# A change to a kernel

A Trainium2 kernel in raw Bass. Each change is traced through the code before it is run; then its result is given, and at the end why.

## The inputs

From the reference program:

~~~python
kernel_name = 'mk_decoder_postln_d1_seqx_r2_2adac8'
~~~

The reference program's inputs, by name, type and shape:

~~~text
x: float32 [16, 224, 512]
ctx_1024: float32 [16, 750, 512]
L0_attn_ln_gamma: float32 [512]
L0_attn_ln_beta: float32 [512]
L0_attn_w_qkv: float32 [512, 3072]
L0_attn_w_out: float32 [1024, 512]
L0_attn_log_temp: float32 [1]
L0_xattn_Wq: float32 [512, 512]
L0_xattn_bq: float32 [512]
L0_xattn_Wk: float32 [512, 512]
L0_xattn_bk: float32 [512]
L0_xattn_Wv: float32 [512, 512]
L0_xattn_bv: float32 [512]
L0_xattn_We: float32 [512, 512]
L0_xattn_be: float32 [512]
L0_ffn_ln1_weight: float32 [512]
L0_ffn_ln1_bias: float32 [512]
L0_ffn_ln2_weight: float32 [512]
L0_ffn_ln2_bias: float32 [512]
L0_ffn_qkv_weight: float32 [768, 512]
L0_ffn_proj_weight: float32 [512, 512]
L0_ffn_router_weight: float32 [512, 8]
L0_ffn_moe_w1: float32 [8, 512, 1024]
L0_ffn_moe_w2: float32 [8, 1024, 512]
~~~

## The kernel

This version passes the check below. Parts that the changes do not touch are left out, as marked.

~~~python
import math
from contextlib import ExitStack, contextmanager
import concourse.bass as bass
from concourse import mybir
F32 = mybir.dt.float32
BF16 = mybir.dt.bfloat16
I32 = mybir.dt.int32
U32 = mybir.dt.uint32
I16 = mybir.dt.int16
I8 = mybir.dt.int8
ALU = mybir.AluOpType
ACT = mybir.ActivationFunctionType
AX = mybir.AxisListType
# ... lines 14 to 17 left out
P = 128
NB, NS, D = 16, 224, 512
T = NB * NS
TT = T // P
KC = D // P
H1, DH1 = 16, 64
IN1 = H1 * DH1
HALF = NS // 2
# ... lines 26 to 30 left out
LG = 4
FLOOR = -0.5 + 2.0 ** -17
AOFF = 129.0
LOW = 128.0
@contextmanager
def phase(nc, prefix, *names):
# ... lines 37 to 41 left out
            def _(pool):
                for s in sems:
                    pool.sem_clear(s)
# ... lines 45 to 59 left out
def decoder_kernel(nc, a, out):
    V, S, G, PE = nc.vector, nc.scalar, nc.gpsimd, nc.tensor
    ctx = ExitStack()
    with ctx:
# ... lines 64 to 69 left out
        def sb(name, shape, dt=F32, st=ctx, side="low"):
# ... lines 71 to 73 left out
            at = was if side == "low" else was - 4 * words
# ... lines 75 to 105 left out
        part = own("part_max", [P, 64])
# ... lines 107 to 114 left out
        with phase(nc, "const", "zero", "id", "ch") as (zero, idn, ch), nc.Block() as block:
            @block.gpsimd
            def _(pool):
                G.memset(ident[:, :], 0.0).then_inc(zero, 1)
                G.memset(ones[:, :], 1.0)
                pool.wait_ge(zero, 1)
                G.affine_select(out=ident[:, :], in_=ident[:, :], compare_op=ALU.not_equal, fill=1.0, base=0,
                                pattern=[[-1, P]], channel_multiplier=1).then_inc(idn, 1)
            @block.vector
            def _(dve):
                dve.wait_ge(idn, 1)
                V.tensor_copy(identb[:, :], ident[:, :])
                V.memset(sc[:, :], 0.0).then_inc(ch, 1)
                V.memset(part[:, :], 0.0)
                dve.wait_ge(ch, 1)
                V.memset(col("eps"), EPS)
        def scale_of(name, partials):
            with phase(nc, "sc" + name, "red", "all", "ch") as (red_done, all_done, chs), nc.Block() as block:
                @block.vector
                def _(dve):
                    V.tensor_reduce(red[:, 0:1], partials, axis=AX.X, op=ALU.max).then_inc(red_done, 1)
                    dve.wait_ge(all_done, 1)
                    pot_scale(nc, Chain(dve, chs), red[:, 1:2], col("s_" + name), col("i_" + name), t8)
                @block.gpsimd
                def _(pool):
                    pool.wait_ge(red_done, 1)
                    G.partition_all_reduce(red[:, 1:2], red[:, 0:1], P, RMAX).then_inc(all_done, 1)
        def absolute_scale(name, partials, unit):
            with phase(nc, "ab" + name, "red", "all", "ch") as (red_done, all_done, chs), nc.Block() as block:
                @block.vector
                def _(dve):
                    V.tensor_reduce(red[:, 0:1], partials, axis=AX.X, op=ALU.max).then_inc(red_done, 1)
# ... lines 147 to 154 left out
                def _(pool):
                    pool.wait_ge(red_done, 1)
                    G.partition_all_reduce(red[:, 1:2], red[:, 0:1], P, RMAX).then_inc(all_done, 1)
# ... lines 158 to 160 left out
                def _(dve):
                    ch = Chain(dve, chs)
                    ch.link(V.tensor_copy(col(name), factors[0]))
                    for f in factors[1:]:
                        ch.link(V.tensor_scalar(col(name), col(name), f, None, ALU.mult))
# ... lines 166 to 194 left out
                def _(dve):
                    statistics(dve, rows, stat, sts, chs, var_done, std_done)
                @block.scalar
                def _(act):
                    deviations(act, stat, var_done, std_done)
        def normalised(prefix, rows, stat, then=None, measured=False):
            per = 1 if then is None else 1 + then.steps
            with phase(nc, prefix, "st", "ch", "var", "std") as (sts, chs, var_done, std_done), nc.Block() as block:
                @block.vector
                def _(dve):
                    if not measured:
                        statistics(dve, rows, stat, sts, chs, var_done, std_done)
                    with dve.Fori(0, TT // LG) as i:
                        ch = Chain(dve, chs, i * per + (0 if measured else 6))
                        tiles = [rows[:, bass.ts(i * LG + q, 1), :].rearrange("p a d -> p (a d)") for q in range(LG)]
                        for q, tile in enumerate(tiles):
                            at = stat[:, bass.ts(i * LG + q, 1), :].rearrange("p a d -> p (a d)")
# ... lines 212 to 217 left out
                def _(act):
                    if not measured:
                        deviations(act, stat, var_done, std_done)
# ... lines 221 to 227 left out
        LX = ExitStack()
        X = sb("x_rows", [P, TT, D], F32, LX, "high")
        stat = sb("ln_stat", [P, TT, 8], F32, LX, "high")
        with ExitStack() as st:
# ... lines 232 to 234 left out
            lv = sb("levels", [P, 3 * IN1], I16, st)
            with phase(nc, "wl", "x", "w", "o", "g", "st", "ch", "var", "std") as (
                    x_in, w_in, o_in, g_in, sts, chs, var_done, std_done), nc.Block() as block:
                @block.sync
                def _(sp):
                    sp.dma_start(X[:, :, :], x_d.rearrange("(t p) d -> p t d", p=P)).then_inc(x_in, 16)
                    sp.dma_start(qkvw[:, :, :], a["L0_attn_w_qkv"].rearrange("(k p) n -> p k n", p=P)).then_inc(w_in, 16)
                    sp.dma_start(outw[:, :, :], a["L0_attn_w_out"].rearrange("(k p) n -> p k n", p=P)).then_inc(o_in, 16)
                    sp.dma_start(gb[:, 0, :], a["L0_attn_ln_gamma"].partition_broadcast(P)).then_inc(g_in, 16)
                    sp.dma_start(gb[:, 1, :], a["L0_attn_ln_beta"].partition_broadcast(P)).then_inc(g_in, 16)
                    sp.dma_start(col("temp_log"), a["L0_attn_log_temp"].partition_broadcast(P)).then_inc(g_in, 16)
                @block.scalar
                def _(act):
                    deviations(act, stat, var_done, std_done)
# ... lines 249 to 293 left out
        with ExitStack() as st:
# ... lines 295 to 306 left out
            with phase(nc, "hq", "ch", "hr", "tr", "pf") as (chs, h_ready, tr_ready, bank_free), nc.Block() as block:
                @block.vector
                def _(dve):
                    with dve.Fori(0, TT // 2) as pair:
                        i = pair * 2
                        for u in range(2):
                            ch = Chain(dve, chs, i + u)
                            dve.wait_ge(bank_free, i + u + 1)
                            ch.link(V.tensor_scalar(lv[:, u, :], X[:, bass.ts(i + u, 1), :].rearrange("p a d -> p (a d)"), col("i_h"), FLOOR, ALU.mult, ALU.add))
                            V.tensor_copy(hb[:, u, :], lv[:, u, :]).then_inc(h_ready, 1)
                @block.tensor
                def _(pe):
                    with pe.Fori(0, TT // 2) as pair:
                        i = pair * 2
                        for u in range(2):
                            pe.wait_ge(h_ready, i + u + 1)
                            for k in range(KC):
                                last = PE.transpose(psum[:, u, :].bitcast(BF16)[:, k * P:(k + 1) * P], hb[:, u, k * P:(k + 1) * P], identb[:, :])
                            last.then_inc(tr_ready, 1)
                @block.scalar
                def _(act):
                    act.sem_inc(bank_free, 2)
                    with act.Fori(0, TT // 2) as pair:
                        i = pair * 2
                        for u in range(2):
                            act.wait_ge(tr_ready, i + u + 1)
                            S.copy(hT[:, :, bass.ts(i + u, P)], psum[:, u, :].bitcast(BF16)[:, 0:D].rearrange("p (k n) -> p k n", k=KC)).then_inc(bank_free, 1)
# ... lines 334 to 343 left out
        with phase(nc, "qm", "mm", "fr") as (mm_done, bank_free), nc.Block() as block:
            @block.tensor
            def _(pe):
                with pe.Fori(0, NOC) as oc:
                    for g, (lo, hi) in enumerate(GROUPS):
                        pe.wait_ge(bank_free, oc * 2 + g + 1)
                        qkv_products(pe, oc, lo, hi).then_inc(mm_done, 1)
            @block.vector
            def _(dve):
                dve.sem_inc(bank_free, 2)
                with dve.Fori(0, NOC) as oc:
                    for g, (lo, hi) in enumerate(GROUPS):
                        dve.wait_ge(mm_done, oc * 2 + g + 1)
                        fence(dve)
                        V.tensor_reduce(part[:, bass.ds(oc * 2 + g, 1)], psum[:, lo:hi, :], axis=AX.XY, op=ALU.max,
                                        apply_absolute_value=True).then_inc(bank_free, 1)
# ... lines 360 to 363 left out
        with ExitStack() as st:
# ... lines 365 to 367 left out
                def _(pe):
                    with pe.Fori(0, 2 * IN1 // P) as oc:
                        for g, (lo, hi) in enumerate(GROUPS):
                            pe.wait_ge(bank_free, oc * 2 + g + 1)
                            qkv_products(pe, oc, lo, hi).then_inc(mm_done, 1)
# ... lines 373 to 384 left out
                def _(act):
                    act.sem_inc(lv_free, 2)
                    with act.Fori(0, 2 * IN1 // P) as oc:
                        for g, (lo, hi) in enumerate(GROUPS):
                            act.wait_ge(lv_ready, oc * 2 + g + 1)
                            S.copy(qk[:, bass.ts(oc, 1), lo * D:hi * D].rearrange("p a n -> p (a n)"),
                                   lv[:, g, 0:hi - lo, :].rearrange("p a n -> p (a n)")).then_inc(lv_free, 1)
            vlv = sb("v_levels", [HALF, 2, IN1], I16, st)
            vb = sb("v_ints", [HALF, 2, IN1], BF16, st)
            with phase(nc, "vq", "mm", "lv", "vr", "lf", "s0", "s1") as (mm_done, lv_ready, v_ready, lv_free, st0, st1), nc.Block() as block:
# ... lines 395 to 429 left out
                def _(sp):
# ... lines 431 to 435 left out
                    for s in stored:
                        sp.wait_ge(s, 16 * (NB + 1))
# ... lines 438 to 442 left out
        def dots(stage, u, hg):
            for j in range(HG):
                h = hg * HG + j
                at = slice(DH1 * (h % 2), DH1 * (h % 2) + DH1)
                for half in range(2):
                    last = PE.matmul(psum[0:HALF, 4 * (hg % 2) + j, half * NS:(half + 1) * NS],
                                     stage[at, u, h // 2, half * HALF:(half + 1) * HALF],
                                     stage[at, u, IN1 // P + h // 2, :], start=True, stop=True)
            return last
        def group_psum(hg):
            return psum[0:HALF, 4 * (hg % 2):4 * (hg % 2) + HG, 0:2 * NS]
        rsum = sb("row_sum", [HALF, NB, 2 * H1], F32, L1)
        stage = sb("qk_of_batch", [P, 2, 2 * IN1 // P, NS], BF16, QK, "high")
        with phase(nc, "dm", "g0", "g1", "us", "mm", "fr", "cl") as (staged0, staged1, used, mm_done, bank_free, cleared), nc.Block() as block:
            staged = (staged0, staged1)
            @block.sync
            def _(sp):
                with sp.Fori(0, NB // 2) as pair:
                    i = pair * 2
                    for u in range(2):
                        sp.wait_ge(used, i + u + 1)
                        fence(sp)
                        sp.dma_start(stage[:, u, :, :], qk[:, :, bass.ts(i + u, NS)]).then_inc(staged[u], 16)
            @block.tensor
            def _(pe):
                pe.sem_inc(used, 2)
                with pe.Fori(0, NB // 2) as pair:
# ... lines 470 to 478 left out
            def _(dve):
                V.memset(part[:, :], 0.0).then_inc(cleared, 1)
                dve.wait_ge(cleared, 1)
                dve.sem_inc(bank_free, 2)
                with dve.Fori(0, NB) as b:
                    for hg in range(NG):
                        dve.wait_ge(mm_done, b * NG + hg + 1)
                        fence(dve)
                        V.tensor_reduce(part[0:HALF, bass.ds(b * NG + hg, 1)], group_psum(hg), axis=AX.XY, op=ALU.max,
                                        apply_absolute_value=True).then_inc(bank_free, 1)
        products("dots_raw", [col("s_qkv"), col("s_qkv"), col("temp")])
        absolute_scale("d", part[:, 0:NB * NG], "dots_raw")
        with phase(nc, "nsd", "ch") as (chs,), nc.Block() as block:
            @block.vector
            def _(dve):
                ch = Chain(dve, chs)
                ch.link(V.tensor_scalar(col("minus_s_d"), col("s_d"), -1.0, None, ALU.mult))
                ch.link(V.tensor_scalar(col("minus_c_d"), col("c_d"), -1.0, None, ALU.mult))
                ch.link(V.tensor_scalar(col("below"), col("c_d"), -0.5, 0.5 - LOW, ALU.mult, ALU.add))
                ch.link(V.tensor_scalar(col("lowest"), col("s_d"), -LOW, None, ALU.mult))
        with ExitStack() as st:
            d8 = sb("dots_levels", [HALF, 2, H1, 2 * NS], I8, st)
# ... lines 501 to 503 left out
            rs_g = sb("row_sum_of_batch", [HALF, 2, 2 * H1], F32, st)
            junk = sb("exp_unused", [HALF, 2, 2 * HG, NS], BF16, st)
            with phase(nc, "dq", "g0", "g1", "us", "mm", "fr", "ch", "lv", "ac", "ex", "rs", "s0", "s1") as (
                    staged0, staged1, used, mm_done, bank_free, chs, lv_ready, group_read, exp_done, sum_kept, st0, st1), nc.Block() as block:
# ... lines 508 to 510 left out
                def _(pe):
                    pe.sem_inc(used, 2)
                    with pe.Fori(0, NB // 2) as pair:
# ... lines 514 to 522 left out
                def _(dve):
                    dve.sem_inc(bank_free, 2)
                    with dve.Fori(0, NB // 2) as pair:
                        i = pair * 2
                        for u in range(2):
                            dve.wait_ge(stored[u], pair * 16 + 16)
                            for hg in range(NG):
# ... lines 530 to 533 left out
                                dve.wait_ge(exp_done, n + 1)
                                raw = group_psum(hg).rearrange("p h (a n) -> p h a n", a=2)
                                ch.link(V.tensor_reduce(rmf[:, g, :], raw, axis=AX.X, op=ALU.max))
# ... lines 537 to 539 left out
                                ch.link(V.scalar_tensor_tensor(
                                    d8[:, u, hg * HG:(hg + 1) * HG, :].rearrange("p h (a n) -> p h a n", a=2), raw, col("minus_c_d")[0:HALF],
                                    top_g[:, g, :].rearrange("p (h a) -> p h a", a=2).unsqueeze(3).broadcast_to([HALF, HG, 2, NS]),
# ... lines 543 to 546 left out
                def _(act):
                    act.sem_inc(exp_done, 2)
                    with act.Fori(0, NB // 2) as pair:
                        i = pair * 2
                        for u in range(2):
                            for hg in range(NG):
                                n = (i + u) * NG + hg
                                act.wait_ge(lv_ready, n + 1)
                                act.wait_ge(exp_done, n + 1)
                                for j in range(2 * HG):
                                    h = hg * HG + j // 2
                                    last = S.activation(junk[:, hg % 2, j, :], d8[:, u, h, (j % 2) * NS:(j % 2 + 1) * NS], ACT.Exp,
                                                        bias=col("lowest")[0:HALF], scale=col("minus_s_d")[0:HALF],
                                                        accum_out=rs_g[:, u, 2 * HG * hg + j:2 * HG * hg + j + 1])
                                last.then_inc(exp_done, 1)
                            act.wait_ge(exp_done, (i + u + 1) * NG + 2)
                            S.copy(rsum[:, bass.ts(i + u, 1), :].rearrange("p a n -> p (a n)"), rs_g[:, u, :]).then_inc(sum_kept, 1)
                @block.sync
                def _(sp):
                    def stage_in(b, u):
                        sp.wait_ge(used, b + 1)
                        fence(sp)
                        sp.dma_start(stage[:, u, :, :], qk[:, :, bass.ts(b, NS)]).then_inc(staged[u], 16)
                    def store(b, u):
                        sp.wait_ge(lv_ready, b * NG + NG)
                        fence(sp)
                        sp.dma_start(d_d[bass.ds(b, 1)].rearrange("a p n -> p (a n)"),
                                     d8[:, u, :, :].rearrange("p h n -> p (h n)")).then_inc(stored[u], 16)
                    for s in stored:
                        sp.sem_inc(s, 16)
                    for u in range(2):
                        stage_in(u, u)
                    with sp.Fori(0, NB // 2 - 1) as pair:
                        for u in range(2):
                            store(pair * 2 + u, u)
                            stage_in(pair * 2 + (u + 2), u)
                    for u in range(2):
                        store(NB - 2 + u, u)
                    for s in stored:
                        sp.wait_ge(s, 8 * NB + 16)
        QK.close()
        ra = sb("inverse_sum_in_levels", [HALF, NB, 2 * H1], F32, L1)
        with phase(nc, "ra", "ch") as (chs,), nc.Block() as block:
            @block.vector
            def _(dve):
                ch = Chain(dve, chs)
                ch.link(V.reciprocal(ra[:, :, :], rsum[:, :, :]))
                ch.link(V.memset(part[:, :], 0.0))
                ch.link(V.tensor_reduce(part[0:HALF, 0:1], ra[:, :, :], axis=AX.XY, op=ALU.max))
        scale_of("a", part[:, 0:1])
        with phase(nc, "rb", "ch") as (chs,), nc.Block() as block:
            @block.vector
            def _(dve):
                V.tensor_scalar(ra[:, :, :], ra[:, :, :], col("i_a")[0:HALF], None, ALU.mult)
# ... lines 601 to 606 stand in the diff
            ra_b = sb("inverse_sum_of_batch", [HALF, 2, 2 * H1], F32, st)
            e = sb("exps", [HALF, 2, 2, 2 * NS], F32, st)
            ab = sb("attn_levels", [HALF, 2, 2, 2 * NS], BF16, st)
            aT = sb("attn_levels_T", [HALF, 2, 2, 2 * NS], BF16, st)
            NP = H1 // 2
            KEEP = 3
            def loop1(eng, body):
                body(0, 0, True)
                body(1, 1, False)
                with eng.Fori(0, NB // 2 - 1) as pair:
                    for u in range(2):
                        body(pair * 2 + (u + 2), u, False)
            def moved_psum(pr):
# ... lines 620 to 627 stand in the diff
                @block.sync
                def _(sp):
                    with sp.Fori(0, NB // 2) as pair:
                        for u in range(2):
                            b = pair * 2 + u
                            sp.wait_ge(exp_done, b * NP + NP)
                            sp.wait_ge(pv_done, b * NP + NP)
                            fence(sp)
# ... lines 636 to 641 stand in the diff
                        n = b * NP + pr
                        act.wait_ge(pv_done, n + 1 + 2 * NP)
                        S.copy(oT[:, pr, bass.ts(b, NS)], psum[:, 4 + pr % 4, 0:NS]).then_inc(kept, 1)
                    def body(b, u, first):
                        act.wait_ge(loaded[u], load_count(b, u))
                        for pr in range(NP):
                            n = b * NP + pr
                            act.wait_ge(a_ready, n + 1)
                            S.activation(e[:, pr % 2, :, :], d8[:, u, 2 * pr:2 * pr + 2, :], ACT.Exp, bias=col("lowest")[0:HALF],
                                         scale=col("minus_s_d")[0:HALF]).then_inc(exp_done, 1)
                            if not (first and pr < KEEP):
                                keep(b if pr >= KEEP else b - 1, (pr - KEEP) % NP)
                    act.sem_inc(kept, 4)
                    act.sem_inc(exp_done, 2 * NP)
                    loop1(act, body)
                    for pr in range(NP - KEEP, NP):
                        keep(NB - 1, pr)
                @block.vector
                def _(dve):
                    def move(b, pr):
                        n = b * NP + pr
                        dve.wait_ge(tr_ready, n + 1)
                        dve.wait_ge(pv_done, n + 2 * NP - 1)
                        V.tensor_scalar(moved_to(pr), moved_psum(pr), col("minus_aoff")[0:HALF], None, ALU.add).then_inc(aT_ready, 1)
                    def body(b, u, first):
                        fence(dve)
                        V.tensor_copy(ra_b[:, u, :], ra[:, bass.ts(b, 1), :].rearrange("p a n -> p (a n)")).then_inc(small, 1)
                        dve.wait_ge(small, b + 1)
                        for pr in range(NP):
                            n = b * NP + pr
                            dve.wait_ge(exp_done, n + 1 + 2 * NP)
                            if not (first and pr < 2):
                                dve.wait_ge(tr_ready, n - 1)
                            for j in range(4):
                                last = V.tensor_scalar(ab[:, pr % 2, j // 2, (j % 2) * NS:(j % 2 + 1) * NS],
                                                       e[:, pr % 2, j // 2, (j % 2) * NS:(j % 2 + 1) * NS],
                                                       ra_b[:, u, 4 * pr + j:4 * pr + j + 1], AOFF - 0.5 + 2.0 ** -15,
                                                       ALU.mult, ALU.add)
                            last.then_inc(a_ready, 1)
                            if not (first and pr < 1):
                                move(b if pr >= 1 else b - 1, (pr - 1) % NP)
                    dve.sem_inc(a_ready, 2)
                    loop1(dve, body)
                    move(NB - 1, NP - 1)
                @block.tensor
                def _(pe):
                    def values(b, u, pr):
                        n = b * NP + pr
                        pe.wait_ge(aT_ready, n + 1)
                        pe.wait_ge(kept, n + 1)
                        for j in range(2):
                            h = 2 * pr + j
                            for mt in range(2):
                                last = PE.matmul(psum[DH1 * j:DH1 * j + DH1, 4 + pr % 4, 0:NS], vb[:, u, mt, h * DH1:(h + 1) * DH1],
                                                 aT[:, pr % 2, j, mt * NS:(mt + 1) * NS], start=(mt == 0), stop=(mt == 1))
                        last.then_inc(pv_done, 1)
                    def body(b, u, first):
                        pe.wait_ge(loaded[u], load_count(b, u))
                        for pr in range(NP):
                            n = b * NP + pr
                            pe.wait_ge(a_ready, n + 3)
                            if not (first and pr < 2):
                                pe.wait_ge(aT_ready, n - 1)
                            for j in range(2):
                                for mt in range(2):
                                    for half in range(2):
                                        at = j * 2 * NS + mt * NS + half * HALF
                                        last = PE.transpose(psum[0:HALF, pr % 2, :].bitcast(BF16)[:, at:at + HALF],
                                                            ab[:, pr % 2, j, half * NS + mt * HALF:half * NS + (mt + 1) * HALF],
                                                            identb[0:HALF, 0:HALF])
                            last.then_inc(tr_ready, 1)
                            if not (first and pr < 1):
                                values(b if pr >= 1 else b - 1, u if pr >= 1 else 1 - u, (pr - 1) % NP)
# ... lines 715 to 727 stand in the diff
            with phase(nc, "oq", "ch") as (chs,), nc.Block() as block:
                @block.vector
                def _(dve):
                    ch = Chain(dve, chs)
                    for k in range(IN1 // P):
                        ch.link(V.tensor_scalar(lv[:, :], oT[:, k, :], col("off_o"), col("c_o"), ALU.add, ALU.mult))
                        ch.link(V.tensor_copy(oq[:, k, :], lv[:, :]))
        OT.close()
        with ExitStack() as st:
            Y = sb("attn_rows", [P, TT, D], F32, st, "high")
            X = sb("x_rows", [P, TT, D], F32, st)
            stat = sb("ln_stat", [P, TT, 8], F32, st)
            ylv = sb("y_levels", [P, LG, D], I16, st)
            with phase(nc, "ow", "x", "mm", "kp") as (x_in, mm_done, kept), nc.Block() as block:
                @block.sync
                def _(sp):
                    sp.dma_start(X[:, :, :], x_d.rearrange("(t p) d -> p t d", p=P)).then_inc(x_in, 16)
                    sp.wait_ge(x_in, 16)
                @block.tensor
                def _(pe):
                    with pe.Fori(0, TT // 2) as pair:
                        i = pair * 2
                        for u in range(2):
                            pe.wait_ge(kept, i + u + 1)
                            for k in range(IN1 // P):
                                last = PE.matmul(psum[:, u, :], oq[:, k, bass.ts(i + u, P)], outw_q[:, k, :],
                                                 start=(k == 0), stop=(k == IN1 // P - 1))
                            last.then_inc(mm_done, 1)
                @block.scalar
                def _(act):
                    act.sem_inc(kept, 2)
                    with act.Fori(0, TT // 2) as pair:
                        i = pair * 2
                        for u in range(2):
                            act.wait_ge(mm_done, i + u + 1)
                            S.copy(Y[:, bass.ts(i + u, 1), :].rearrange("p a d -> p (a d)"), psum[:, u, :]).then_inc(kept, 1)
                @block.vector
                def _(dve):
                    with dve.Fori(0, TT) as i:
                        dve.wait_ge(kept, i + 3)
                        fence(dve)
                        V.tensor_reduce(part[:, bass.ts(i, 1)], Y[:, bass.ts(i, 1), :].rearrange("p a d -> p (a d)"), axis=AX.X,
                                        op=ALU.max, apply_absolute_value=True)
            products("y_raw", [col("s_o"), col("s_wout")])
            absolute_scale("y", part[:, 0:TT], "y_raw")
            with phase(nc, "yx", "ch") as (chs,), nc.Block() as block:
                @block.vector
                def _(dve):
                    with dve.Fori(0, TT // LG) as i:
                        ch = Chain(dve, chs, i * 2)
                        for q in range(LG):
                            y = Y[:, bass.ts(i * LG + q, 1), :].rearrange("p a d -> p (a d)")
# ... lines 780 to 782 left out
                        for q in range(LG):
                            x = X[:, bass.ts(i * LG + q, 1), :].rearrange("p a d -> p (a d)")
                            done = V.scalar_tensor_tensor(x, ylv[:, q, :], col("s_y"), x, ALU.mult, ALU.add)
                        ch.link(done)
            normalised("na", X, stat)
            with phase(nc, "xo", "x") as (x_out,), nc.Block() as block:
                @block.sync
                def _(sp):
                    sp.dma_start(x1_d.rearrange("(t p) d -> p t d", p=P), X[:, :, :]).then_inc(x_out, 16)
                    sp.wait_ge(x_out, 16)
# ... lines 793 to 799 left out
        HIGH_Q, REST_Q, HIGH2_Q, MAX_Q = (slice(DH2 * i, DH2 * i + n) for i, n in enumerate((DH2, DH2, DH2, GH)))
# ... lines 801 to 804 left out
        ctxT_h, ctxT_l = (own("ctx_T_" + n, [P, KC, NK], F32R, L2) for n in ("high", "rest"))
        x1T_h, x1T_l = (own("x1_T_" + n, [P, KC, NS], F32R, L2) for n in ("high", "rest"))
        kst = own("k_stacks", [3 * DH2 + GH, 2, GH, NK], F32R, L2)
        qst = own("q_stacks", [3 * DH2 + GH, 2, GH, NS], F32R, L2)
# ... lines 809 to 816 left out
        av = sb("values_and_inverse_sums", [P, 2, NS], F32, L2)
        o2T = sb("out_T", [P, NG2, NS], F32, L2)
# ... lines 819 to 823 left out
        with ExitStack() as st:
            W = {n: sb(f"W{n}", [P, KC, D], F32, st) for n in "qkv"}
            with phase(nc, "w2", "w", "h") as (w_in, high), nc.Block() as block:
# ... lines 827 to 837 left out
                def _(act):
                    act.wait_ge(w_in, 16 * 8)
                    for n in "qkv":
                        S.copy(Wh[n][:, :, :], W[n][:, :, :]).then_inc(high, 1)
                @block.vector
                def _(dve):
                    for r in range(2):
                        for j in range(GH):
                            V.tensor_copy(kst[ONE_K, r, j, :], ident[0:GH, j:j + 1].broadcast_to([GH, NK]))
                    for i, n in enumerate("qkv"):
                        dve.wait_ge(high, i + 1)
                        V.tensor_tensor(Wl[n][:, :, :], W[n][:, :, :], Wh[n][:, :, :].bitcast(F32), ALU.subtract)
        ctx_r = sb("ctx_rows", [MC, MT, D], F32, L2)
        prob = sb("exps_by_key", [MC, STAGES, GH, 2, NS], F32, L2)
        with phase(nc, "x2", "c", "x0", "x1", "ctr", "umm", "uhi", "ure", "vmv", "kmm", "khi", "kre", "ktw", "mmm", "mfr", "tmm", "nmx", "smm", "ex",
                   "avm", "avr", "ord", "pch", "dch", "omm", "ofr", "st") as (
                ctx_in, x_in0, x_in1, ctx_read, u_mm, u_high, u_rest, v_moved, kq_mm, kq_high, kq_rest, kq_twice, m_mm, m_free, t_mm, nmx_ready,
                s_mm, exp_done, av_mm, av_read, o_ready, pch, dch, o_mm, o_read, r2_out), nc.Block() as block:
            x_in = (x_in0, x_in1)
            def loop(eng, first, body):
                first()
                with eng.Fori(0, NB // 2 - 1) as pair:
                    for u in range(2):
                        body(pair * 2 + u, u, False)
                body(NB - 2, 0, False)
                body(NB - 1, 1, True)
# ... lines 864 to 871 left out
            def unit_places(k, ctx_to, x_to):
                if k < MT:
                    places = [(ctx_to[:, :, k * MC:(k + 1) * MC], slice(0, MC))]
                    if k == MT - 1:
                        places.append((ctx_to[:, :, NCTX:NK], slice(MC - 2, MC)))
                    return places
                return [(x_to[:, :, (k - MT) * HALF:(k - MT + 1) * HALF], slice(0, HALF))]
# ... lines 879 to 896 left out
            def _(sp):
                def load(b, u):
# ... lines 899 to 903 left out
                    sp.dma_start(x1_r[:, u, :, :], x1_d[bass.ts(b, NS), :].rearrange("(t p) d -> p t d", p=HALF)).then_inc(x_in[u], 16)
                def body(b, u, last):
                    if not last:
                        load(b + 1, 1 - u)
                    sp.wait_ge(o_read, 2 * b + 4)
                    fence(sp)
                    sp.dma_start(r2_d[bass.ts(b, NS), :].rearrange("(t p) d -> p t d", p=HALF), y2[:, :, :]).then_inc(r2_out, 16)
# ... lines 911 to 913 left out
                sp.wait_ge(r2_out, 16 * (NB + 1))
# ... lines 915 to 939 left out
            def _(pe):
# ... lines 941 to 982 left out
                def row_max(b, u, g, r, last):
# ... lines 984 to 986 left out
                    pe.wait_ge(exp_done, n * (STEPS_V * GH))
# ... lines 988 to 1011 left out
                def scores(b, g, r, t, heads):
                    n = b * NG2 + g
                    for j in heads:
                        i = t * GH + j
                        if i >= 2:
                            pe.wait_ge(exp_done, n * (STEPS_V * GH) + i - 1)
# ... lines 1018 to 1021 left out
                def values(b, u, g, t):
                    n = b * NG2 + g
                    pe.wait_ge(exp_done, n * (STEPS_V * GH) + (t + 1) * GH)
# ... lines 1025 to 1069 left out
            def _(act):
# ... lines 1071 to 1082 left out
                def body(b, u, last):
                    for g in range(NG2):
# ... lines 1085 to 1088 left out
                        for t in range(STEPS_V):
                            act.wait_ge(av_mm, n * STEPS_V + t + 1)
                            for j in range(GH):
                                i = t * GH + j
                                act.wait_ge(s_mm, n * (STEPS_V * GH) + i + 1)
                                S.activation(prob[:, (g * STEPS_V + t) % STAGES, j, :, :], psum[0:MC, 4 + i % 2, 0:2 * NS].rearrange("p (a n) -> p a n", a=2),
                                             ACT.Exp, scale=SCALE2).then_inc(exp_done, 1)
# ... lines 1096 to 1105 left out
            def _(dve):
# ... lines 1107 to 1126 left out
                def attended(b, g, ch):
# ... lines 1128 to 1131 left out
                    V.reciprocal(av[:, 1, :], psum[:, 3, 0:NS]).then_inc(av_read, 1)
                def body(b, u, last):
                    ch = Chain(dve, dch, b * STEPS)
                    for g in range(NG2):
                        n = b * NG2 + g
                        for m in range(2 * GH):
                            dve.wait_ge(m_mm, n * (2 * GH) + m + 1)
                            V.tensor_reduce(rmx[:, g % 2, m % 2, m // 2:m // 2 + 1], psum[0:HALF, 4 + 2 * (m % 2):6 + 2 * (m % 2), 0:HC],
                                            axis=AX.XY, op=ALU.max).then_inc(m_free, 1)
# ... lines 1141 to 1175 left out
        SLOTS = E * CAP
# ... lines 1177 to 1202 left out
        with ExitStack() as st:
# ... lines 1204 to 1207 left out
            with phase(nc, "w3", "x", "w", "io", "ch", "tr", "mv", "st", "lc", "var", "std") as (
# ... lines 1209 to 1220 left out
                def _(pool):
                    G.iota(ids[:, 0, :], [[0, P]], base=0, channel_multiplier=1)
                    G.iota(ids[:, 1, :], [[1, P]], base=0, channel_multiplier=0).then_inc(iota_done, 1)
# ... lines 1224 to 1258 left out
                def _(act):
                    deviations(act, stat, var_done, std_done)
# ... lines 1261 to 1275 left out
            def _(dve):
                ch = Chain(dve, scaled)
                ch.link(V.tensor_tensor(stat[:, :, 3], stat[:, :, 2], stat[:, :, 2], ALU.mult))
                ch.link(V.tensor_tensor(stat[:, :, 7], stat[:, :, 7], stat[:, :, 3], ALU.mult))
                inverse_deviations(dve, stat, chs, var_done, std_done)
            @block.scalar
            def _(act):
                deviations(act, stat, var_done, std_done)
# ... lines 1284 to 1294 left out
        with phase(nc, "a3", "ln", "fm", "fa", "fd", "sm", "st", "ex", "pr", "tm", "ta", "td", "am", "aT", "pm", "rs", "ch") as (
# ... lines 1296 to 1305 left out
            def _(pe):
# ... lines 1307 to 1328 left out
                def body(g, u, more, more_ln):
# ... lines 1330 to 1352 left out
                    pe.wait_ge(aT_ready, g + 1)
# ... lines 1354 to 1361 left out
            def _(act):
# ... lines 1363 to 1368 left out
                def exps(g, c):
# ... lines 1370 to 1373 left out
                    last.then_inc(exp_done, 1)
                def body(g, u, more, more_ln):
# ... lines 1376 to 1385 left out
                    S.copy(aoT[:, :, :], psum[:, 4, :].rearrange("p (k n) -> p k n", k=KC)).then_inc(aT_ready, 1)
# ... lines 1387 to 1391 left out
            def _(dve):
                PER = 3 + 4 * KV + 1
                def normed(g, u, ch):
                    at = stat[:, bass.ts(g, 1), :].rearrange("p a d -> p (a d)")
# ... lines 1396 to 1409 left out
                def body(g, u, more, more_ln):
# ... lines 1411 to 1417 left out
                    def probabilities(c):
                        dve.wait_ge(exp_done, g * KV + c + 1)
# ... lines 1420 to 1459 left out
        with ExitStack() as st:
            tile_r = sb("ln2_tile", [P, 2, D], F32, st)
            xT2 = sb("ln2_T", [P, 2, KC, P], F32, st)
            with phase(nc, "rt", "cp", "tm", "tv", "lm", "lr", "z", "o") as (copied, t_mm, t_act, l_mm, l_read, zeroed, rows_out), nc.Block() as block:
                @block.sync
                def _(sp):
                    sp.dma_start(l2_d.rearrange("(p g) d -> p g d", p=P), h1[:, :, :]).then_inc(rows_out, 16)
                    sp.wait_ge(zeroed, 1)
                    sp.dma_start(tid_d.rearrange("(a n) b -> a (n b)", a=80), zero_ids[:, :]).then_inc(rows_out, 16)
                    sp.wait_ge(rows_out, 32)
                @block.gpsimd
                def _(pool):
                    G.memset(zero_ids[:, :], 0).then_inc(zeroed, 1)
                    G.iota(row_id[:, :], [[1, TT]], base=0, channel_multiplier=TT)
                @block.vector
                def _(dve):
                    with dve.Fori(0, TT // 2) as pair:
                        i = pair * 2
                        for u in range(2):
                            dve.wait_ge(t_mm, i + u + 1)
                            fence(dve)
                            V.tensor_copy(tile_r[:, u, :], h1[:, bass.ts(i + u, 1), :].rearrange("p a d -> p (a d)")).then_inc(copied, 1)
# ... lines 1482 to 1508 left out
                def _(act):
# ... lines 1510 to 1512 left out
                    def body(i, u, more):
                        if more:
                            moved(i + 1, 1 - u)
                        act.wait_ge(l_mm, i + 1)
                        S.copy(logit[:, bass.ts(i, 1), :].rearrange("p a e -> p (a e)"), psum[:, 2 + u, 0:E]).then_inc(l_read, 1)
# ... lines 1518 to 1522 left out
        with ExitStack() as st:
# ... lines 1524 to 1536 left out
            with phase(nc, "sl", "id", "tp", "df", "ex", "ch", "ready", "mm", "w", "tk") as (
                    ids_done, tp, diff, exp2_done, chs, counted, ranked, written, chain_top), nc.Block() as block:
                @block.gpsimd
                def _(pool):
                    G.iota(e_id[:, :], [[1, E]], base=0, channel_multiplier=0, allow_small_or_imprecise_dtypes=True).then_inc(ids_done, 1)
# ... lines 1542 to 1549 left out
                def _(act):
                    act.wait_ge(diff, 1)
                    S.activation(e2[:, 1, :], e2[:, 0, :], ACT.Exp).then_inc(exp2_done, 1)
                @block.tensor
                def _(pe):
                    pe.wait_ge(counted, 1)
                    PE.matmul(psum[:, 0, 0:E], earlier_p[:, :], total[:, :], start=True, stop=True).then_inc(ranked, 1)
# ... lines 1557 to 1604 left out
        TS = HALF
# ... lines 1606 to 1620 left out
        with ExitStack() as st:
            tr = sb("token_of_slot_rows", [SLOTS // TS, TS], I32, st)
            tf = sb("token_of_slot_float", [SLOTS // TS, TS], F32, st)
            with phase(nc, "tid", "l", "c", "t") as (loaded, cast, t_mm), nc.Block() as block:
                @block.sync
                def _(sp):
                    sp.dma_start(tr[:, :], tid_d.rearrange("(a n) b -> a (n b)", n=TS)).then_inc(loaded, 16)
                @block.vector
                def _(dve):
                    dve.wait_ge(loaded, 16)
                    V.tensor_copy(tf[:, :], tr[:, :]).then_inc(cast, 1)
                    dve.wait_ge(t_mm, 1)
                    V.tensor_copy(tids[:, :], psum[0:TS, 0, 0:SLOTS // TS])
                @block.tensor
                def _(pe):
                    pe.wait_ge(cast, 1)
                    PE.transpose(psum[0:TS, 0, 0:SLOTS // TS], tf[:, :], ident[0:SLOTS // TS, 0:SLOTS // TS]).then_inc(t_mm, 1)
        with phase(nc, "mo", "w1", "w2", "u1", "u2", "h1", "h2", "r1", "r2", "id", "g0", "g1", "xr", "tm", "th", "tr", "fm", "fd", "ge", "gh", "gr", "gu",
# ... lines 1639 to 1656 left out
            def _(sp):
# ... lines 1658 to 1667 left out
                def body(e, v, q, b, u, more):
                    if q == 0 and not (isinstance(e, int) and e == E - 1):
                        load(e + 1)
                    sp.wait_ge(y_moved, b + 1)
                    fence(sp)
                    sp.dma_start(y_d[bass.ts(b, BT * TS), :].rearrange("(t p) d -> p t d", p=TS), yr[:, u, :, :]).then_inc(stored[u], 16)
# ... lines 1674 to 1677 left out
            def _(pool):
                def gather(b, u):
                    pool.wait_ge(x_read, b + 1)
                    fence(pool)
                    G.tensor_copy(tid_b[:, u, :], tids[:, bass.ts(b, BT)]).then_inc(ids_ready, 1)
# ... lines 1683 to 1688 left out
                def body(e, v, q, b, u, more):
                    if more:
                        gather(b + 1, 1 - u)
# ... lines 1692 to 1826 left out
        with ExitStack() as st:
# ... lines 1828 to 1831 left out
            with phase(nc, "cb", "id", "us", "ch", "g0", "g1", "g2", "g3") as (ids_ready, used, chs, *g_in), nc.Block() as block:
                @block.gpsimd
                def _(pool):
                    with pool.Fori(0, TT // AHEAD) as pair:
                        i = pair * AHEAD
                        for u in range(AHEAD):
                            pool.wait_ge(used, i + u + 1)
                            fence(pool)
                            G.tensor_copy(slot_t[:, u, :], slot_r[:, bass.ts(i + u, 1), :].rearrange("p a k -> p (a k)")).then_inc(ids_ready, 1)
# ... lines 1841 to 1863 left out
            def _(sp):
                sp.dma_start(out_d.rearrange("(p g) d -> p g d", p=P), base[:, :, :]).then_inc(x_out, 16)
                sp.wait_ge(x_out, 16)
# ... lines 1867 to 1879 left out
~~~

## The check

Each version is built for the chip and then run in the instruction-level simulator with its race detector on. The run must end, and the outputs must be finite and agree with the reference within bounds. A version can fail by a data race, a semaphore race, a deadlock, NaN or inf, wrong values, a read of memory that it has not written, or a refusal by the build. The simulator fills memory that was never written with NaN and refuses most reads of bytes that still belong to an earlier tile.

## Change 1, to the kernel above

~~~diff
--- before.py
+++ after.py
@@ -601,6 +601,7 @@
                 V.memset(col("minus_aoff"), -AOFF)
         OT = ExitStack()
         oT = sb("out_ints_T", [P, IN1 // P, T], F32, OT, "high")
+        omax = sb("out_max_over_batches", [P, H1 // 2, NS], F32, OT, "high")
         with ExitStack() as st:
             d8 = sb("dots_levels", [HALF, 2, H1, 2 * NS], I8, st)
             vb = sb("v_ints", [HALF, 2, 2, IN1], BF16, st)
@@ -620,8 +621,8 @@
                 return psum[0:HALF, pr % 2, :].bitcast(BF16)[:, 0:4 * NS]
             def moved_to(pr):
                 return aT[:, pr % 2, :, :].rearrange("p h n -> p (h n)")
-            with phase(nc, "av", "l0", "l1", "sm", "ex", "ab", "tr", "at", "pv", "kp") as (
-                    ld0, ld1, small, exp_done, a_ready, tr_ready, aT_ready, pv_done, kept), nc.Block() as block:
+            with phase(nc, "av", "l0", "l1", "sm", "ex", "ab", "tr", "at", "pv", "kp", "lg") as (
+                    ld0, ld1, small, exp_done, a_ready, tr_ready, aT_ready, pv_done, kept, larger), nc.Block() as block:
                 loaded = (ld0, ld1)
                 def load_count(b, u):
                     return b * 16 + (32 if u == 0 else 16)
@@ -636,6 +637,15 @@
                             sp.dma_start(d8[:, u, :, :].rearrange("p h n -> p (h n)"),
                                          d_d[bass.ds(b, 1)].rearrange("a p n -> p (a n)")).then_inc(loaded[u], 16)
                             sp.dma_start(vb[:, u, :, :], v_d[bass.ds(b * 2, 2)].rearrange("a p n -> p a n")).then_inc(loaded[u], 16)
+                @block.gpsimd
+                def _(pool):
+                    G.memset(omax[:, :, :], 0.0).then_inc(larger, 1)
+                    with pool.Fori(0, NB // 2) as pair:
+                        for u in range(2):
+                            b = pair * 2 + u
+                            pool.wait_ge(kept, b * NP + NP + 4)
+                            pool.wait_ge(larger, b + 1)
+                            G.tensor_tensor(omax[:, :, :], omax[:, :, :], oT[:, :, bass.ts(b, NS)], ALU.abs_max).then_inc(larger, 1)
                 @block.scalar
                 def _(act):
                     def keep(b, pr):
@@ -715,13 +725,8 @@
                     pe.sem_inc(pv_done, 2 * NP)
                     loop1(pe, body)
                     values(NB - 1, (NB - 1) % 2, NP - 1)
-        with phase(nc, "om", "ch") as (chs,), nc.Block() as block:
-            @block.vector
-            def _(dve):
-                for k in range(IN1 // P):
-                    V.tensor_reduce(part[:, k:k + 1], oT[:, k, :], axis=AX.X, op=ALU.max, apply_absolute_value=True)
         products("out_raw", [col("s_a"), col("s_qkv")])
-        absolute_scale("o", part[:, 0:IN1 // P], "out_raw")
+        absolute_scale("o", omax[:, :, :].rearrange("p k n -> p (k n)"), "out_raw")
         oq = sb("out_levels_T", [P, IN1 // P, T], BF16, L1)
         with ExitStack() as st:
             lv = sb("out_levels", [P, T], I16, st)
~~~

### Trace

1. Hunks in order.
- Hunk 1 adds `omax`, `[P, 8, 224]` F32, 7168 bytes per partition, on the high side under `OT`, after `oT`.
- Hunk 2 adds a semaphore `larger` ("lg") to phase "av".
- Hunk 3 adds a gpsimd program: a memset of `omax`, then 16 `tensor_tensor` steps reading `oT` and updating `omax`, with waits on `kept` and `larger`.
- Hunk 4 removes phase "om" (eight reduces of `oT` into `part[:, 0:8]`) and gives `absolute_scale("o", ...)` the flattened `omax`.

2. Space. `oT` takes 8·3584·4 = 114688 bytes. The added pressure is greatest where `oq` (8·3584·2 = 57344) and `lv` (7168) are live with `oT`: 179200 before, 186368 after. The usable partition is about 208 KiB by the Trainium skill's SBUF page, so about 26,400 remain for persistent tensors. Visible ones include `rsum` and `ra`, 2048 each. `outw_q[:, k, :]` over eight k of 512, if BF16, takes 8192, with small constants besides. Those add up to roughly 14 KiB, but the declarations are partly left out and an exact total cannot be formed. Inside "av" the sum is lower: 114688 + 7168 + 28672 + 8192 + 256 + 7168 + 3584 + 3584 = 173312. No printed line shows an overflow.

3. Allocation order. Does a second high tensor under `OT` break the stack? `OT` closes in reverse, freeing `omax` and then `oT`. `OT.close()` comes after `absolute_scale("o", ...)`, which is the last reader of `omax`. The `with ExitStack() as st` in between holds low tensors only. The lifetime covers every use.

4. The counts of `kept`. Act does `act.sem_inc(kept, 4)`, and each `keep` does `S.copy(oT[:, pr, bass.ts(b, NS)], ...).then_inc(kept, 1)`. With NP = 8, batch b is completely written when `kept` = 4 + 8(b+1). Pool waits for `b * NP + NP + 4`, the same number.
- b = 0: the wait is 12. In `body(0, 0, True)`, pr = 3..7 keep chunks 0..4. In `body(1, 1, False)`, pr = 0..2 keep chunks 5..7 of batch 0. Eight copies plus four give 12.
- b = 7: the wait is 68 = 4 + 64.
- b = 15: the wait is 132. The tail `for pr in range(NP - KEEP, NP): keep(NB - 1, pr)` supplies the last three, ending at 4 + 128 = 132.

5. Could a smaller set of copies meet the wait? Only Act increments `kept`, its queue is strict FIFO by the skill, and each increment is attached to the copy that produces the data. At 8b+12 all chunks of batches 0..b are in. Act may then be writing batch b+1, whose columns `bass.ts(b+1, NS)` are disjoint from those Pool reads. `oT` is never rewritten inside the phase, so a slow Pool causes no write-after-read fault. The read of `oT` is closed by `pool.wait_ge(kept, b * NP + NP + 4)`.

6. Are all bytes of `oT` written? `psum[:, 4 + pr % 4, 0:NS]` spans 128 partitions, filled by j = 0 and 1 at `DH1 * j`. The eight pr values fill the second dimension. No unwritten byte is read.

7. The chain on `omax`. The memset brings `larger` to 1. Iteration b waits for b+1, then adds one: b = 0 waits for 1, b = 1 for 2, b = 15 for 16, final value 17. The skill warns that consecutive Pool instructions are not ordered between the Q7 cores. Here each step waits for the completion count of its predecessor, so the read-modify-write in place is ordered. Only Pool touches `larger`, so no foreign increment can meet a wait.

8. Does the new program create a cycle? Nothing on Act, Vector, PE or Sync waits on `larger`; Pool only consumes `kept`. Act's `keep` depends on `pv_done`, PE on `kept` and `aT_ready`, unchanged. Pool therefore cannot hold them back, except for the shared SBUF ports, which costs time only.

9. The missing `fence(pool)`. In "cb" and "mo" a Pool instruction with a dynamic slice follows `fence(pool)`; the new `tensor_tensor` with `bass.ts(b, NS)` has none. The body of `fence` is left out. Dynamic slices are also used straight after a wait in printed code, for instance `act.wait_ge(mm_done, i + u + 1)` and then `S.copy(Y[:, bass.ts(i + u, 1), :]...)`. That is Act and not Pool, so it does not decide the Pool case. By data dependences, the two waits cover everything the new instruction reads and writes. What else the fence may guard remains a residual risk.

10. Operand legality. `omax` and `oT` are both F32 in SBUF, all 128 partitions, starting at partition 0, shape `[128, 8, 224]` on all three operands. No PSUM operand is given to GpSimd. Elementwise `TENSOR_TENSOR` on GpSimd is listed by the skill, which does not say whether `abs_max` is accepted there. That is the main open build question; no printed line decides it.

11. Values. With `abs_max` giving max(|a|, |b|), `omax` after 16 steps is the largest |oT| over batches for each (partition, chunk, column), starting from 0. The old path took max |oT| over all T per chunk into `part[:, k]`, and then a max over k. The new `V.tensor_reduce(red[:, 0:1], partials, axis=AX.X, op=ALU.max)` takes the max over 8·224 = 1792 values. It needs no absolute value because `omax` is non-negative. Max is exact in fp32, so the per-partition result is identical. The flattening "p k n -> p (k n)" is contiguous.

12. Handover to the next phase. `products("out_raw", ...)` stands between, and then Vector reads `omax`. The last `tensor_tensor` has no explicit waiter, so the read relies on the end of the Block. The same handover once carried `oT` from Act's last `keep` to "om", whose reduces had no wait. Whether Pool's last instruction gets the same treatment rests on `nc.Block()`, which is for all engines alike. The phase's clear of `larger`, on Pool, rests on the same boundary. No separate race appears.

13. What went with "om". It had one unused semaphore and wrote `part[:, 0:8]`. The next use of `part` is `absolute_scale("y", part[:, 0:TT], ...)`, whose 28 columns are all written in "ow" first. The `oT` reads in "oq" follow later blocks, and no remaining wait depended on "om".

14. Weighing. The riskiest new access is Pool's read of `oT` while Act is still copying; it is closed by the count 8b+12, which matches the initial 4. The in-place update is closed by `pool.wait_ge(larger, b + 1)`. Open points, in order, are acceptance of `abs_max` on GpSimd, the absent fence and the unseen space total. None shows a failure in the printed lines, so the forecast is a pass with a build refusal as the main alternative.

Verdict before the run: it passes the check (chance of passing: 77 in 100).

### Result

The version was refused by the build.

~~~text
AssertionError: tensor_tensor on nc.gpsimd: abs_max with in0 dt.float32, in1 dt.float32 and out dt.float32 has no Pool-engine datapath: with a floating-point out the Pool engine runs only pow, or add, subtract and mult on floating-point inputs (neuron-cc: NCC_IBIR766 "the Pool engine only supports pow/add/subtract/mult for float TensorTensor", or NCC_IXCG966 / NCC_IXCG083 when in0 is a 32- or 64-bit integer); use nc.vector.tensor_tensor
  line 1882, in kernel: decoder_kernel(nc, args, out)
  line 640, in decoder_kernel: @block.gpsimd
  line 648, in _: G.tensor_tensor(omax[:, :, :], omax[:, :, :], oT[:, :, bass.ts(b, NS)], ALU.abs_max).then_inc(larger, 1)
~~~

## Why change 1 failed

Another version passed the same check. Against the failing version (the hunks that bear on the fault; 4 others are left out):

~~~diff
--- before.py
+++ after.py
@@ -601,7 +601,6 @@
                 V.memset(col("minus_aoff"), -AOFF)
         OT = ExitStack()
         oT = sb("out_ints_T", [P, IN1 // P, T], F32, OT, "high")
-        omax = sb("out_max_over_batches", [P, H1 // 2, NS], F32, OT, "high")
         with ExitStack() as st:
             d8 = sb("dots_levels", [HALF, 2, H1, 2 * NS], I8, st)
             vb = sb("v_ints", [HALF, 2, 2, IN1], BF16, st)
@@ -621,8 +620,8 @@
                 return psum[0:HALF, pr % 2, :].bitcast(BF16)[:, 0:4 * NS]
             def moved_to(pr):
                 return aT[:, pr % 2, :, :].rearrange("p h n -> p (h n)")
-            with phase(nc, "av", "l0", "l1", "sm", "ex", "ab", "tr", "at", "pv", "kp", "lg") as (
-                    ld0, ld1, small, exp_done, a_ready, tr_ready, aT_ready, pv_done, kept, larger), nc.Block() as block:
+            with phase(nc, "av", "l0", "l1", "sm", "ex", "ab", "ap", "tr", "at", "pv", "kp") as (
+                    ld0, ld1, small, exp_done, a_ready, a_pool, tr_ready, aT_ready, pv_done, kept), nc.Block() as block:
                 loaded = (ld0, ld1)
                 def load_count(b, u):
                     return b * 16 + (32 if u == 0 else 16)
@@ -637,15 +636,22 @@
                             sp.dma_start(d8[:, u, :, :].rearrange("p h n -> p (h n)"),
                                          d_d[bass.ds(b, 1)].rearrange("a p n -> p (a n)")).then_inc(loaded[u], 16)
                             sp.dma_start(vb[:, u, :, :], v_d[bass.ds(b * 2, 2)].rearrange("a p n -> p a n")).then_inc(loaded[u], 16)
+                def levels(on, u, pr, j):
+                    at = slice((j % 2) * NS, (j % 2 + 1) * NS)
+                    return on.tensor_scalar(ab[:, pr % 2, j // 2, at], e[:, pr % 2, j // 2, at], ra_b[:, u, 4 * pr + j:4 * pr + j + 1],
+                                            AOFF - 0.5 + 2.0 ** -15, ALU.mult, ALU.add)
                 @block.gpsimd
                 def _(pool):
-                    G.memset(omax[:, :, :], 0.0).then_inc(larger, 1)
-                    with pool.Fori(0, NB // 2) as pair:
-                        for u in range(2):
-                            b = pair * 2 + u
-                            pool.wait_ge(kept, b * NP + NP + 4)
-                            pool.wait_ge(larger, b + 1)
-                            G.tensor_tensor(omax[:, :, :], omax[:, :, :], oT[:, :, bass.ts(b, NS)], ALU.abs_max).then_inc(larger, 1)
+                    def body(b, u, first):
+                        pool.wait_ge(small, b + 1)
+                        for pr in range(NP):
+                            n = b * NP + pr
+                            pool.wait_ge(exp_done, n + 1 + 2 * NP)
+                            if not (first and pr < 2):
+                                pool.wait_ge(tr_ready, n - 1)
+                            levels(G, u, pr, 3).then_inc(a_pool, 1)
+                    pool.sem_inc(a_pool, 2)
+                    loop1(pool, body)
                 @block.scalar
                 def _(act):
                     def keep(b, pr):
@@ -725,8 +732,13 @@
                     pe.sem_inc(pv_done, 2 * NP)
                     loop1(pe, body)
                     values(NB - 1, (NB - 1) % 2, NP - 1)
+        with phase(nc, "om", "ch") as (chs,), nc.Block() as block:
+            @block.vector
+            def _(dve):
+                for k in range(IN1 // P):
+                    V.tensor_reduce(part[:, k:k + 1], oT[:, k, :], axis=AX.X, op=ALU.max, apply_absolute_value=True)
         products("out_raw", [col("s_a"), col("s_qkv")])
-        absolute_scale("o", omax[:, :, :].rearrange("p k n -> p (k n)"), "out_raw")
+        absolute_scale("o", part[:, 0:IN1 // P], "out_raw")
         oq = sb("out_levels_T", [P, IN1 // P, T], BF16, L1)
         with ExitStack() as st:
             lv = sb("out_levels", [P, T], I16, st)
~~~

The added Pool instruction is `G.tensor_tensor(omax[:, :, :], omax[:, :, :], oT[:, :, bass.ts(b, NS)], ALU.abs_max)`. Both `omax` and `oT` are made by `sb(...)` with `F32`, so both inputs and the output are float32. The deciding rule comes from the message: with a floating-point output, a Pool `tensor_tensor` runs only pow, or add, subtract and mult on floating-point inputs. `abs_max` is none of these, so the builder asserts while it traces that line, before any wait or count matters. The shapes, the partitions and the semaphores play no part.

The passing version removes the instruction together with `omax`, `larger` and the memset. It restores phase "om", where `V.tensor_reduce(part[:, k:k + 1], oT[:, k, :], ..., op=ALU.max, apply_absolute_value=True)` takes the maximum on the Vector engine, and `absolute_scale("o", part[:, 0:IN1 // P], "out_raw")` reads that again. This cures the fault, since no Pool `abs_max` is left. That version gives Pool other work instead: `levels(G, u, pr, 3)`, a `tensor_scalar` with `ALU.mult, ALU.add`, which the check accepted. That split is a separate change and not part of the cure.

On a chip. The build refuses this version, so no program exists and nothing reaches a chip.

The trace in hindsight. Step 10 reached the right place and left it undecided. It wrote that the Trainium skill "does not say whether `abs_max` is accepted there", called this "the main open build question; no printed line decides it", and step 14 still forecast a pass. An operation absent from every Pool use in the printed code was taken as probably legal. The engine, operation and dtypes all stood in the added line and the two `sb` declarations. Every printed Vector absolute maximum uses `apply_absolute_value=True` on `nc.vector`; no printed line but the added one gives Pool a maximum of two tensors. The full list of legal float operations is stated by the message.

Recounted, the waits of steps 4 and 7 agree: `kept` reaches 12, 68 and 132, and `larger` ends at 17. The run stopped at the build, so those counts, the missing fence of step 9 and the space of step 2 were not run. Step 2's sum for "av" is false: `d8` is `[HALF, 2, H1, 2 * NS]` in I8, so it takes 2·16·448 = 14336 bytes and not 28672, and the sum is 158976 and not 173312. The error is an overestimate and does not change the forecast.

To carry over. When a change gives `nc.gpsimd` a float32 `tensor_tensor`, check the ALU operation first: by the message only pow, add, subtract and mult are built, so an `abs_max` is refused however well its waits are counted.
